# A change to a kernel

A Trainium2 kernel in Tile for eight cores. Each change is traced through the code before it is run; then its result is given, and at the end why.

## The inputs

From the reference program:

~~~python
kernel_name = 'mk_early_fusion_d1_tok_img768_r4_755968'
~~~

The reference program's inputs, by name, type and shape, before any split over the cores:

~~~text
x: bfloat16 [32, 64, 64, 3]
txt: bfloat16 [32, 32, 192]
L0_tok_W: bfloat16 [768, 192]
L0_tok_b: bfloat16 [192]
L0_tok_pos_emb: bfloat16 [16, 192]
L0_attn_Wq: bfloat16 [192, 192]
L0_attn_bq: bfloat16 [192]
L0_attn_Wk: bfloat16 [192, 192]
L0_attn_bk: bfloat16 [192]
L0_attn_Wv: bfloat16 [192, 192]
L0_attn_bv: bfloat16 [192]
L0_attn_Wo: bfloat16 [192, 192]
L0_attn_bo: bfloat16 [192]
L0_ffn_gate_w: bfloat16 [8, 192]
L0_ffn_w13: bfloat16 [8, 1024, 192]
L0_ffn_w2: bfloat16 [8, 192, 512]
L0_ffn_norm_w: bfloat16 [8, 192]
~~~

## The kernel

This version passes the check below.

~~~python
import numpy as np
import ml_dtypes
from concourse import mybir, bass
F32 = mybir.dt.float32
BF = mybir.dt.bfloat16
HF = mybir.dt.float16
U32 = mybir.dt.uint32
ALU = mybir.AluOpType
ACT = mybir.ActivationFunctionType
AX = mybir.AxisListType
CORES = ("core_a", "core_b", "hbm")
NEG = -1.0e30
def input_shard_spec():
    return {
        "x": (CORES, None, None, None),
        "txt": (CORES, None, None),
        "L0_ffn_w13": (CORES, None, None),
        "L0_ffn_w2": (CORES, None, None),
        "L0_ffn_norm_w": (CORES, None),
    }
def _consts():
    bf = ml_dtypes.bfloat16
    where = {}
    parts = []
    pos = [0]
    def add(name, arr, dt):
        n = arr.shape[1]
        a = np.zeros((128, n + (n % 2 if dt is not np.float32 else 0)), np.float32)
        a[: arr.shape[0], :n] = arr
        raw = np.ascontiguousarray(a.astype(dt)).view(np.float32)
        where[name] = (pos[0], raw.shape[1], n, dt)
        pos[0] += raw.shape[1]
        parts.append(raw)
    p = np.arange(96)
    inv = 1.0 / 10000.0 ** (np.arange(96, dtype=np.float32) * 2.0 / 192)
    ang = np.arange(48, dtype=np.float32)[:, None] * inv[None, :]
    cos, sin = np.cos(ang), np.sin(ang)
    cT = np.zeros((96, 2, 192), np.float32)
    sT = np.zeros((96, 2, 192), np.float32)
    for t in range(2):
        s = 2 * (p % 24) + t
        cT[:, t, 0::2] = cos[s]
        cT[:, t, 1::2] = cos[s]
        sT[:, t, 0::2] = -sin[s]
        sT[:, t, 1::2] = sin[s]
    add("identf", np.eye(96), np.float32)
    add("cos", cT.reshape(96, 384), np.float32)
    add("sin", sT.reshape(96, 384), np.float32)
    add("identh", np.eye(112), np.float16)
    idd = np.zeros((96, 112))
    idd[0:48, 0:48] = np.eye(48)
    idd[0:48, 64:112] = np.eye(48)
    add("identdup", idd, bf)
    q = np.arange(48)
    add("mask", np.where(q[None, :] > q[:, None], NEG, 0.0), bf)
    add("strict", (p[:, None] < p[None, :]).astype(np.float32), bf)
    add("incl", (p[:, None] <= p[None, :]).astype(np.float32), bf)
    add("ones", np.ones((96, 96)), bf)
    add("iota8", np.tile(np.arange(8.0), (96, 1)), np.float32)
    big = np.concatenate(parts, 1)
    sel = np.zeros((128, 2, 96))
    for b in range(4):
        for i in range(8):
            for t in range(2):
                sel[2 * i + t, t, b * 24 + i] = 1
                sel[16, t, b * 24 + i] = 1
    first = np.concatenate([np.eye(128), sel.reshape(128, 192)], 1).astype(bf)
    selt = np.zeros((8, 96, 8), np.float32)
    for pid in range(8):
        selt[pid, :, :pid] = 1.0
    return big, where, first, selt
def kernel(tc, ins, outs):
    nc = tc.nc
    out = outs[0]
    groups = [list(range(8))]
    big_np, where, first_np, selt_np = _consts()
    big_d = nc.inline_tensor(big_np, name="big_const")
    first_d = nc.inline_tensor(first_np, name="first_const")
    selt_d = nc.inline_tensor(selt_np, name="selt_const")
    V, A, G, T, S = nc.vector, nc.scalar, nc.gpsimd, nc.tensor, nc.sync
    with (
        tc.sbuf_pool(name="sb", bufs=1) as sb,
        tc.sbuf_pool(name="wk", bufs=3) as wk,
        tc.psum_pool(name="ph", bufs=1) as ph,
        tc.psum_pool(name="pb", bufs=5) as pb,
        tc.psum_pool(name="pw", bufs=2) as pw,
    ):
        def big(shape, dt=F32, name="big"):
            return pb.tile(shape, dt, tag="big", name=name)
        A.preload_act_table_set("natural_log_exp_and_others")
        xs = sb.tile([128, 384], BF, name="xs")
        S.dma_start(out=xs[:], in_=ins["x"][:].flatten().rearrange("(p f) -> p f", p=128))
        cf = sb.tile([128, 320], BF, name="cf")
        A.dma_start(out=cf[:], in_=first_d[:])
        tokw = sb.tile([96, 8, 192], BF, name="tokw")
        tokwd = ins["L0_tok_W"].rearrange("(j r) n -> r j n", r=96)
        S.dma_start(out=tokw[:, 0:4], in_=tokwd[:, 0:4])
        A.dma_start(out=tokw[:, 4:8], in_=tokwd[:, 4:8])
        wq = sb.tile([97, 2, 4, 192], BF, name="wq")
        for n, nm in enumerate(["q", "k", "v", "o"]):
            (S if n % 2 == 0 else A).dma_start(out=wq[0:96, :, n, :], in_=ins["L0_attn_W" + nm].rearrange("(c r) n -> r c n", r=96))
        cst = sb.tile([128, big_np.shape[1]], F32, name="cst")
        S.dma_start(out=cst[:], in_=big_d[:])
        w13n = sb.tile([128, 2, 4, 192], BF, name="w13n")
        A.dma_start(out=w13n[:], in_=ins["L0_ffn_w13"][0].rearrange("(f p c) d -> p f c d", f=2, c=4))
        w2n = sb.tile([96, 2, 512], BF, name="w2n")
        S.dma_start(out=w2n[:], in_=ins["L0_ffn_w2"][0].rearrange("(c r) h -> r c h", r=96))
        base = sb.tile([96, 2, 192], BF, name="base")
        V.memset(base[:], 0.0)
        posb = sb.tile([17, 192], BF, name="posb")
        G.dma_start(out=posb[0:16], in_=ins["L0_tok_pos_emb"][:])
        G.dma_start(out=posb[16:17], in_=ins["L0_tok_b"][:].unsqueeze(0))
        for b in range(4):
            G.dma_start(out=base[b * 24 + 8 : b * 24 + 24].rearrange("p t d -> p (t d)"),
                        in_=ins["txt"][b].rearrange("(i t) d -> i (t d)", t=2))
        for n, nm in enumerate(["q", "k", "v", "o"]):
            G.dma_start(out=wq[96:97, 1, n, :], in_=ins["L0_attn_b" + nm][:].unsqueeze(0))
        nw = sb.tile([96, 2], BF, name="nw")
        G.dma_start(out=nw[:], in_=ins["L0_ffn_norm_w"][0].rearrange("(c r) -> r c", r=96))
        gwn = sb.tile([8, 192], BF, name="gwn")
        G.dma_start(out=gwn[:], in_=ins["L0_ffn_gate_w"][:])
        selr = sb.tile([96, 8], F32, name="selr")
        pid = nc.gpsimd.partition_id()
        G.dma_start(out=selr[:], in_=selt_d[bass.ds(pid, 1)].squeeze(0))
        def C(name, p0, p1):
            o, w, n, dt = where[name]
            ap = cst[p0:p1, o : o + w]
            if dt is np.float16:
                ap = ap.bitcast(HF)
            elif dt is not np.float32:
                ap = ap.bitcast(BF)
            return ap[:, 0:n]
        ident = cf[:, 0:128]
        identh = C("identh", 0, 112)
        identf = C("identf", 0, 96)
        epsb = sb.tile([96, 1], F32, name="epsb")
        V.memset(epsb[:], 1e-5)
        xte = sb.tile([96, 8, 2, 4, 24], BF, name="xte")
        V.memset(xte[:], 0.0)
        hnT = sb.tile([97, 2, 192], HF, name="hnT")
        V.memset(hnT[96:97], 1.0)
        hnL = sb.tile([96, 2, 192], HF, name="hnL")
        oT = sb.tile([97, 2, 192], HF, name="oT")
        V.memset(oT[96:97], 1.0)
        qk = [sb.tile([96, 2, 12, 4, 16], HF, name=f"qk{t}") for t in range(2)]
        for t in range(2):
            V.memset(qk[t][:, :, :, 3, :], 0.0)
        v2 = sb.tile([128, 4, 6, 34], HF, name="v2")
        V.memset(v2[:], 0.0)
        V.memset(v2[0:48, :, :, 16], 1.0)
        V.memset(v2[64:112, :, :, 33], 1.0)
        Pm = [sb.tile([112, 12, 64], HF, name=f"Pm{p}") for p in range(2)]
        for p in range(2):
            V.memset(Pm[p][:, :, 48:64], 0.0)
        G.tensor_scalar(out=wq[0:96, :, 0, :], in0=wq[0:96, :, 0, :], scalar1=0.25, scalar2=None, op0=ALU.mult)
        G.tensor_scalar(out=wq[96:97, 1, 0, :], in0=wq[96:97, 1, 0, :], scalar1=0.25, scalar2=None, op0=ALU.mult)
        xv = sb.tile([128, 4, 2, 48], BF, name="xv")
        V.tensor_copy(out=xv[:], in_=xs[:].rearrange("p (a w f) -> p w a f", a=2, w=4))
        xT = big([96, 4, 128], BF, "xT")
        for w in range(4):
            T.transpose(xT[:, w, :], xv[:, w].rearrange("p a f -> p (a f)"), ident)
        for w in range(4):
            o = xte[:, :, w % 2, :, :].rearrange("p j b (h u) -> p j b h u", u=2)[:, :, :, 0:4, w // 2]
            i = xT[:, w, :].rearrange("p (b h j) -> p j b h", b=4, h=4)
            if w % 2 == 0:
                V.tensor_copy(out=o, in_=i)
            else:
                A.copy(out=o, in_=i)
        H = ph.tile([96, 2, 192], F32, name="H")
        ps = cf[0:17, 128:320].rearrange("p (t q) -> p t q", t=2)
        T.matmul(H[:], lhsT=ident[0:96, 0:96], rhs=base[:], start=True, stop=False, skip_group_check=True)
        for t in range(2):
            T.matmul(H[:, t, :], lhsT=ps[:, t, :], rhs=posb[:], start=False, stop=False, skip_group_check=True)
            for j in range(8):
                T.matmul(H[:, t, :], lhsT=xte[:, j, t].rearrange("p b i -> p (b i)"), rhs=tokw[:, j, :], start=False, stop=(j == 7), skip_group_check=True)
        def ln_stats(name):
            st = sb.tile([96, 2, 6], F32, name=name + "st")
            mv = sb.tile([96, 2, 2], F32, name=name + "mv")
            for t in range(2):
                V.bn_stats(out=st[:, t], in_=H[:, t])
            for t in range(2):
                V.bn_aggr(out=mv[:, t], in_=st[:, t])
            return mv
        mv1 = ln_stats("a")
        lnv1 = sb.tile([96, 2], F32, name="lnv1")
        rs1 = sb.tile([96, 2], F32, name="rs1")
        A.activation(out=lnv1[:], in_=mv1[:, :, 1], func=ACT.Ln, bias=epsb[:])
        A.activation(out=rs1[:], in_=lnv1[:], func=ACT.Exp, scale=-0.5)
        hn = sb.tile([96, 2, 192], F32, name="hn")
        hp = big([96, 2, 2, 96], F32, "hp")
        for t in range(2):
            V.tensor_scalar(out=hn[:, t], in0=H[:, t], scalar1=mv1[:, t, 0:1], scalar2=rs1[:, t : t + 1], op0=ALU.subtract, op1=ALU.mult)
            for c in range(2):
                T.transpose(hp[:, c, t, :], hn[:, t, c * 96 : c * 96 + 96], identf)
        for t in range(2):
            hi = hnT[0:96].rearrange("p c (q t) -> p c t q", t=2)[:, :, t]
            lo = hnL[:].rearrange("p c (q t) -> p c t q", t=2)[:, :, t]
            A.copy(out=hi, in_=hp[:, :, t])
            V.tensor_tensor(out=lo, in0=hp[:, :, t], in1=hi, op=ALU.subtract)
        qs = sb.tile([128, 6, 192], HF, name="qs")
        ks = sb.tile([128, 6, 192], HF, name="ks")
        for t in range(2):
            a = big([96, 2, 96, 2], F32, "a")
            af = a[:].rearrange("p n i u -> p (n i u)")
            for i, (src, c) in enumerate([(hnT, 0), (hnL, 0), (hnL, 1), (hnT, 1)]):
                kk = 97 if i == 3 else 96
                T.matmul(af, lhsT=src[0:kk, c].rearrange("p (q t) -> p t q", t=2)[:, t, :], rhs=wq[0:kk, c, 0:2, :], start=(i == 0), stop=(i == 3))
            t1 = wk.tile([96, 2, 96, 2], F32, name="t1")
            t2 = wk.tile([96, 2, 96, 2], F32, name="t2")
            cs = C("cos", 0, 96).rearrange("p (t i u) -> p t i u", t=2, u=2)[:, t]
            sn = C("sin", 0, 96).rearrange("p (t i u) -> p t i u", t=2, u=2)[:, t]
            V.tensor_tensor(out=t1[:].rearrange("p n i u -> p n (i u)"), in0=a[:].rearrange("p n i u -> p n (i u)"),
                            in1=cs.rearrange("p i u -> p (i u)").unsqueeze(1).to_broadcast([96, 2, 192]), op=ALU.mult)
            for u in range(2):
                V.tensor_tensor(out=t2[:, :, :, u], in0=a[:, :, :, 1 - u], in1=sn[:, :, u].unsqueeze(1).to_broadcast([96, 2, 96]), op=ALU.mult)
            r = wk.tile([96, 2, 12, 16], F32, name="r")
            V.tensor_tensor(out=r[:].rearrange("p n h d -> p (n h d)"), in0=t1[:].rearrange("p n i u -> p (n i u)"), in1=t2[:].rearrange("p n i u -> p (n i u)"), op=ALU.add)
            hl = qk[t]
            A.copy(out=hl[:, :, :, 0, :], in_=r[:])
            G.tensor_copy(out=hl[:, 0, :, 2, :], in_=hl[:, 0, :, 0, :])
            G.tensor_copy(out=hl[:, 1, :, 1, :], in_=hl[:, 1, :, 0, :])
            V.tensor_tensor(out=hl[:, 0, :, 1, :], in0=r[:, 0], in1=hl[:, 0, :, 0, :], op=ALU.subtract)
            V.tensor_tensor(out=hl[:, 1, :, 2, :], in0=r[:, 1], in1=hl[:, 1, :, 0, :], op=ALU.subtract)
            for n, dst in enumerate([qs, ks]):
                tp = big([128, 6, 96], HF, "tp")
                for g in range(6):
                    T.transpose(tp[:, g, :], hl[:, n, 2 * g : 2 * g + 2].rearrange("p h s d -> p (h s d)"), identh[0:96, 0:96])
                o = dst[:].rearrange("p g (q t) -> p g t q", t=2)[:, :, t]
                (V.tensor_copy if n == 0 else A.copy)(out=o, in_=tp[:])
        vp = big([112, 4, 96], F32, "vp")
        for b in range(4):
            for par in range(2):
                for c in range(2):
                    kk = 96 + c
                    T.matmul(vp[64 * par : 64 * par + 48, b, :], lhsT=hnT[0:kk, c, b * 48 : b * 48 + 48],
                             rhs=wq[0:kk, c, 2, :].rearrange("p (g u d) -> p u g d", u=2, d=16)[:, par], start=(c == 0), stop=(c == 1))
        for par in range(2):
            A.copy(out=v2[64 * par : 64 * par + 48, :, :, 17 * par : 17 * par + 16], in_=vp[64 * par : 64 * par + 48].rearrange("p b (g d) -> p b g d", d=16))
        identdup = C("identdup", 0, 96)
        maskb = C("mask", 0, 96).unsqueeze(1).to_broadcast([96, 6, 48])
        for p in range(2):
            sc = [big([112, 6, 48], F32, "s") for _ in range(2)]
            for par in range(2):
                T.matmul(sc[par][:], lhsT=identdup, rhs=maskb, start=True, stop=False, skip_group_check=True)
            for par in range(2):
                for bb in range(2):
                    b = 2 * p + bb
                    for g in range(6):
                        T.matmul(sc[par][64 * bb : 64 * bb + 48, g, :], lhsT=qs[64 * par : 64 * par + 64, g, b * 48 : b * 48 + 48],
                                 rhs=ks[64 * par : 64 * par + 64, g, b * 48 : b * 48 + 48], start=False, stop=True, skip_group_check=True)
                mn = wk.tile([112, 6], F32, name="mn")
                V.tensor_reduce(out=mn[:], in_=sc[par][:], axis=AX.X, op=ALU.max, negate=True)
                for g in range(6):
                    A.activation(out=Pm[p][:, 2 * g + par, 0:48], in_=sc[par][:, g, :], func=ACT.Exp, bias=mn[:, g : g + 1])
            pt = big([128, 6, 112], HF, "pt")
            for g in range(6):
                T.transpose(pt[:, g, :], Pm[p][:, 2 * g : 2 * g + 2, :].rearrange("p h k -> p (h k)"), identh)
            PT = wk.tile([128, 6, 112], HF, name="PT")
            V.tensor_copy(out=PT[:, 0:3], in_=pt[:, 0:3])
            A.copy(out=PT[:, 3:6], in_=pt[:, 3:6])
            o = big([112, 12, 17], F32, "o")
            for g in range(6):
                for bb in range(2):
                    mm = 64 if bb == 0 else 48
                    T.matmul(o[64 * bb : 64 * bb + mm, 2 * g : 2 * g + 2, :], lhsT=PT[:, g, 64 * bb : 64 * bb + mm], rhs=v2[:, 2 * p + bb, g, :], start=True, stop=True)
            rec = wk.tile([112, 12], F32, name="rec")
            V.reciprocal(out=rec[:], in_=o[:, :, 16])
            on = wk.tile([112, 12, 16], HF, name="on")
            V.tensor_tensor(out=on[:], in0=o[:, :, 0:16], in1=rec[:].unsqueeze(2).to_broadcast([112, 12, 16]), op=ALU.mult)
            po = big([96, 2, 112], HF, "po")
            for c in range(2):
                T.transpose(po[:, c, :], on[:, 6 * c : 6 * c + 6, :].rearrange("p h d -> p (h d)"), identh)
            for bb in range(2):
                b = 2 * p + bb
                (V.tensor_copy if bb == 0 else A.copy)(out=oT[0:96, :, b * 48 : b * 48 + 48], in_=po[:, :, 64 * bb : 64 * bb + 48])
        nwf = sb.tile([96, 2], F32, name="nwf")
        wm13 = sb.tile([96, 2, 1024], BF, name="wm13")
        wm2 = sb.tile([128, 768], BF, name="wm2")
        wall13 = sb.tile([96, 8, 2048], BF, name="wall13")
        wall2 = sb.tile([128, 8, 768], BF, name="wall2")
        with tc.high_priority():
            V.tensor_copy(out=nwf[:], in_=nw[:])
            for c in range(2):
                pA = pw.tile([96, 8, 128], BF, tag="w", name="pA")
                for f in range(8):
                    T.transpose(pA[:, f, :], w13n[:, f // 4, f % 4, c * 96 : c * 96 + 96], ident)
                A.activation(out=wm13[:, c], in_=pA[:].rearrange("p f n -> p (f n)"), func=ACT.Copy, scale=nwf[:, c : c + 1])
            pC = pw.tile([128, 4, 192], BF, tag="w", name="pC")
            for c in range(4):
                for d in range(2):
                    T.transpose(pC[:, c, d * 96 : d * 96 + 96], w2n[:, d, :].rearrange("p (h c) -> p h c", c=4)[:, :, c], ident[0:96, 0:96])
            A.copy(out=wm2[:], in_=pC[:].rearrange("p c n -> p (c n)"))
            with tc.collective(replica_groups=groups, shared_outs=[wall13[:], wall2[:]], sems=2) as cc:
                inc = cc.remote_dma_broadcast_einops(wall13[:], wm13[:].rearrange("p c n -> p (c n)"), remote_sem=cc.sems[0], repeat="R p c -> S p R c")
                inc2 = cc.remote_dma_broadcast_einops(wall2[:], wm2[:], remote_sem=cc.sems[1], repeat="R p c -> S p R c")
                cc.wait_inc(cc.sems[0], inc, acquire=[wall13[:]])
                cc.wait_inc(cc.sems[1], inc2, acquire=[wall2[:]])
        pG = pw.tile([96, 2, 8], BF, tag="w", name="pG")
        for c in range(2):
            T.transpose(pG[:, c, :], gwn[:, c * 96 : c * 96 + 96], ident[0:8, 0:8])
        gT = sb.tile([96, 2, 8], F32, name="gT")
        V.tensor_copy(out=gT[:], in_=pG[:])
        for t in range(2):
            for c in range(2):
                kk = 96 + c
                T.matmul(H[:, t, :], lhsT=oT[0:kk, c].rearrange("p (q t) -> p t q", t=2)[:, t, :], rhs=wq[0:kk, c, 3, :], start=False, stop=(c == 1), skip_group_check=True)
        mv2 = ln_stats("b")
        vv = sb.tile([96, 2, 2], F32, name="vv")
        V.tensor_scalar(out=vv[:, 0], in0=mv2[:, :, 1], scalar1=1.0 + 2.5e-7, scalar2=2.5e-12, op0=ALU.mult, op1=ALU.add)
        V.tensor_scalar(out=vv[:, 1], in0=mv2[:, :, 1], scalar1=1e-5, scalar2=None, op0=ALU.add)
        lv = sb.tile([96, 2, 2], F32, name="lv")
        A.activation(out=lv[:], in_=vv[:], func=ACT.Ln)
        zs = sb.tile([96, 2], F32, name="zs")
        A.activation(out=zs[:], in_=lv[:, 0], func=ACT.Exp, scale=-0.5)
        dl = sb.tile([96, 2], F32, name="dl")
        G.tensor_tensor(out=dl[:], in0=lv[:, 0], in1=lv[:, 1], op=ALU.subtract)
        ir = sb.tile([96, 2], F32, name="ir")
        A.activation(out=ir[:], in_=dl[:], func=ACT.Exp, scale=0.5)
        hir = sb.tile([96, 2], F32, name="hir")
        G.tensor_scalar(out=hir[:], in0=ir[:], scalar1=0.5, scalar2=None, op0=ALU.mult)
        z = sb.tile([96, 2, 192], F32, name="z")
        for t in range(2):
            V.tensor_scalar(out=z[:, t], in0=H[:, t], scalar1=mv2[:, t, 0:1], scalar2=zs[:, t : t + 1], op0=ALU.subtract, op1=ALU.mult)
        zp = big([96, 2, 2, 96], F32, "zp")
        for t in range(2):
            for c in range(2):
                T.transpose(zp[:, c, t, :], z[:, t, c * 96 : c * 96 + 96], identf)
        zb = sb.tile([96, 2, 192], BF, name="zb")
        V.tensor_copy(out=zb[:], in_=zp[:].rearrange("p k t q -> p k (t q)"))
        zf = sb.tile([96, 2, 192], F32, name="zf")
        V.tensor_copy(out=zf[:], in_=zp[:].rearrange("p k t q -> p k (t q)"))
        m8 = sb.tile([96, 2, 8], F32, name="m8")
        i8 = sb.tile([96, 2, 8], U32, name="i8")
        lg = big([96, 2, 8], F32, "lg")
        for t in range(2):
            for c in range(2):
                T.matmul(lg[:, t], lhsT=zf[:, c, t * 96 : t * 96 + 96], rhs=gT[:, c, :], start=(c == 0), stop=(c == 1))
        for t in range(2):
            V.max(out=m8[:, t], in_=lg[:, t])
            V.max_index(out=i8[:, t], in_max=m8[:, t], in_values=lg[:, t])
        ixf = sb.tile([96, 2, 2], F32, name="ixf")
        V.tensor_copy(out=ixf[:], in_=i8[:, :, 0:2])
        oh = sb.tile([96, 2, 2, 8], F32, name="oh")
        V.tensor_tensor(out=oh[:].rearrange("p t k e -> p (t k) e"),
                        in0=C("iota8", 0, 96).unsqueeze(1).to_broadcast([96, 4, 8]),
                        in1=ixf[:].rearrange("p t k -> p (t k)").unsqueeze(2).to_broadcast([96, 4, 8]), op=ALU.is_equal)
        mk = sb.tile([96, 2, 8], BF, name="mk")
        V.tensor_tensor(out=mk[:], in0=oh[:, :, 0], in1=oh[:, :, 1], op=ALU.add)
        pos = big([96, 3, 8], F32, "pos")
        strict, incl, ones = C("strict", 0, 96), C("incl", 0, 96), C("ones", 0, 96)
        T.matmul(pos[:, 2], lhsT=ones, rhs=mk[:, 0], start=True, stop=False)
        T.matmul(pos[:, 2], lhsT=ones, rhs=mk[:, 1], start=False, stop=True)
        for t in range(2):
            T.matmul(pos[:, t], lhsT=(strict if t == 0 else incl), rhs=mk[:, 0], start=True, stop=False)
            T.matmul(pos[:, t], lhsT=strict, rhs=mk[:, 1], start=False, stop=True)
        cnt = sb.tile([96, 8], F32, name="cnt")
        V.tensor_copy(out=cnt[:], in_=pos[:, 2])
        lpos = sb.tile([96, 2, 8], F32, name="lpos")
        V.tensor_copy(out=lpos[:], in_=pos[:, 0:2])
        call = sb.tile([96, 8, 8], F32, name="call")
        with tc.collective(replica_groups=groups, shared_outs=[call[:]], sems=1) as cc:
            inc = cc.remote_dma_broadcast_einops(call[:], cnt[:], remote_sem=cc.sems[0], repeat="R p c -> S p R c")
            cc.wait_inc(cc.sems[0], inc, acquire=[call[:]])
        df = sb.tile([96, 2], F32, name="df")
        V.tensor_tensor(out=df[:], in0=m8[:, :, 0], in1=m8[:, :, 1], op=ALU.subtract)
        V.tensor_tensor(out=df[:], in0=df[:], in1=hir[:], op=ALU.mult)
        th = sb.tile([96, 2], F32, name="th")
        A.activation(out=th[:], in_=df[:], func=ACT.Tanh)
        w12 = sb.tile([96, 2, 2], F32, name="w12")
        V.tensor_scalar(out=w12[:, :, 0], in0=th[:], scalar1=0.5, scalar2=0.5, op0=ALU.mult, op1=ALU.add)
        V.tensor_scalar(out=w12[:, :, 1], in0=th[:], scalar1=-0.5, scalar2=0.5, op0=ALU.mult, op1=ALU.add)
        tw = sb.tile([96, 2, 2, 8], F32, name="tw")
        V.tensor_tensor(out=tw[:].rearrange("p t k e -> p (t k) e"), in0=oh[:].rearrange("p t k e -> p (t k) e"),
                        in1=w12[:].rearrange("p t k -> p (t k)").unsqueeze(2).to_broadcast([96, 4, 8]), op=ALU.mult)
        cw0 = sb.tile([96, 2, 8], F32, name="cw0")
        V.tensor_tensor(out=cw0[:], in0=tw[:, :, 0], in1=tw[:, :, 1], op=ALU.add)
        bsel = sb.tile([96, 8, 8], F32, name="bsel")
        V.tensor_tensor(out=bsel[:], in0=call[:], in1=selr[:].unsqueeze(2).to_broadcast([96, 8, 8]), op=ALU.mult)
        bs = sb.tile([96, 8], F32, name="bs")
        V.tensor_reduce(out=bs[:], in_=bsel[:].rearrange("p r e -> p e r"), axis=AX.X, op=ALU.add)
        V.tensor_tensor(out=lpos[:], in0=lpos[:], in1=bs[:].unsqueeze(1).to_broadcast([96, 2, 8]), op=ALU.add)
        cw = sb.tile([96, 2, 8], F32, name="cw")
        V.scalar_tensor_tensor(out=cw[:], in0=lpos[:], scalar=480.0, in1=cw0[:], op0=ALU.is_lt, op1=ALU.mult)
        sw = sb.tile([96, 2], F32, name="sw")
        V.tensor_reduce(out=sw[:], in_=cw[:], axis=AX.X, op=ALU.add)
        V.tensor_tensor(out=sw[:], in0=sw[:], in1=ir[:], op=ALU.mult)
        acc = sb.tile([96, 2, 192], F32, name="acc")
        for t in range(2):
            V.scalar_tensor_tensor(out=acc[:, t], in0=z[:, t], scalar=sw[:, t : t + 1], in1=H[:, t], op0=ALU.mult, op1=ALU.add)
        mine = sb.tile([96, 2, 192], BF, name="mine")
        for e in range(8):
            y = pw.tile([96, 2, 192], F32, tag="w", name="y")
            a = wk.tile([128, 4, 192], BF, name="a")
            for hf in range(2):
                g = big([128, 2, 192], F32, "g")
                u = big([128, 2, 192], F32, "u")
                for ci in range(2):
                    for dst, f in ((g, 0), (u, 4)):
                        c = f + hf * 2 + ci
                        for k in range(2):
                            T.matmul(dst[:, ci], lhsT=wall13[:, e, k * 1024 + c * 128 : k * 1024 + c * 128 + 128], rhs=zb[:, k], start=(k == 0), stop=(k == 1))
                sg = wk.tile([128, 2, 192], BF, name="sg")
                A.activation(out=sg[:], in_=g[:], func=ACT.Silu)
                V.tensor_tensor(out=a[:, 2 * hf : 2 * hf + 2], in0=sg[:], in1=u[:], op=ALU.mult)
            for t in range(2):
                for c in range(4):
                    T.matmul(y[:, t], lhsT=a[:, c, t * 96 : t * 96 + 96], rhs=wall2[:, e, c * 192 : c * 192 + 192], start=(c == 0), stop=(c == 3))
            for t in range(2):
                V.scalar_tensor_tensor(out=(mine if e == 7 else acc)[:, t], in0=y[:, t], scalar=cw[:, t, e : e + 1], in1=acc[:, t], op0=ALU.mult, op1=ALU.add)
        every = sb.tile([96, 8, 384], BF, name="every")
        with tc.collective(replica_groups=groups, shared_outs=[every[:]], sems=1) as cc:
            inc = cc.remote_dma_broadcast_einops(every[:], mine[:].rearrange("p t d -> p (t d)"), remote_sem=cc.sems[0], repeat="R p c -> S p R c")
            cc.wait_inc(cc.sems[0], inc, acquire=[every[:]])
        S.dma_start(out=out[:].flatten().rearrange("(r p f) -> p r f", r=8, p=96), in_=every[:])
~~~

## The check

Each version is built for the chip and then run in the instruction-level simulator with its race detector on. The run must end, and the outputs must be finite and agree with the reference within bounds. A version can fail by a data race, a semaphore race, a deadlock, NaN or inf, wrong values, a read of memory that it has not written, or a refusal by the build. The simulator fills memory that was never written with NaN and refuses most reads of bytes that still belong to an earlier tile. Tile gives a tile its slot at its first write; tiles of one tag take their slots in the order in which the code first writes them, while other ready work may be reordered; a deadlock over slots is found when the kernel is built.

## Change 1, to the kernel above

~~~diff
--- before.py
+++ after.py
@@ -34,37 +34,28 @@
     p = np.arange(96)
     inv = 1.0 / 10000.0 ** (np.arange(96, dtype=np.float32) * 2.0 / 192)
     ang = np.arange(48, dtype=np.float32)[:, None] * inv[None, :]
-    cos, sin = np.cos(ang), np.sin(ang)
-    cT = np.zeros((96, 2, 192), np.float32)
-    sT = np.zeros((96, 2, 192), np.float32)
-    for t in range(2):
-        s = 2 * (p % 24) + t
-        cT[:, t, 0::2] = cos[s]
-        cT[:, t, 1::2] = cos[s]
-        sT[:, t, 0::2] = -sin[s]
-        sT[:, t, 1::2] = sin[s]
-    add("identf", np.eye(96), np.float32)
-    add("cos", cT.reshape(96, 384), np.float32)
-    add("sin", sT.reshape(96, 384), np.float32)
-    add("identh", np.eye(112), np.float16)
-    idd = np.zeros((96, 112))
-    idd[0:48, 0:48] = np.eye(48)
-    idd[0:48, 64:112] = np.eye(48)
+    s = 2 * (p % 24)[:, None] + np.arange(2)[None, :]
+    add("cos", np.cos(ang)[s].reshape(96, 192), np.float32)
+    add("sin", np.sin(ang)[s].reshape(96, 192), np.float32)
+    q = np.arange(48)
+    idd = np.zeros((48, 112))
+    idd[:, 0:48] = np.eye(48)
+    idd[:, 64:112] = np.eye(48)
     add("identdup", idd, bf)
-    q = np.arange(48)
     add("mask", np.where(q[None, :] > q[:, None], NEG, 0.0), bf)
+    add("maskT", np.where(q[:, None] > q[None, :], NEG, 0.0), bf)
+    blk = np.zeros((112, 112))
+    blk[0:48, 0:64] = 1
+    blk[64:112, 64:112] = 1
+    add("blk", blk, np.float16)
+    add("delta", idd.T, np.float16)
     add("strict", (p[:, None] < p[None, :]).astype(np.float32), bf)
     add("incl", (p[:, None] <= p[None, :]).astype(np.float32), bf)
-    add("ones", np.ones((96, 96)), bf)
     add("iota8", np.tile(np.arange(8.0), (96, 1)), np.float32)
     big = np.concatenate(parts, 1)
-    sel = np.zeros((128, 2, 96))
-    for b in range(4):
-        for i in range(8):
-            for t in range(2):
-                sel[2 * i + t, t, b * 24 + i] = 1
-                sel[16, t, b * 24 + i] = 1
-    first = np.concatenate([np.eye(128), sel.reshape(128, 192)], 1).astype(bf)
+    perm = np.zeros((128, 96))
+    perm[p, (p % 4) * 24 + p // 4] = 1
+    first = np.concatenate([np.eye(128), perm], 1).astype(bf)
     selt = np.zeros((8, 96, 8), np.float32)
     for pid in range(8):
         selt[pid, :, :pid] = 1.0
@@ -90,29 +81,28 @@
         A.preload_act_table_set("natural_log_exp_and_others")
         xs = sb.tile([128, 384], BF, name="xs")
         S.dma_start(out=xs[:], in_=ins["x"][:].flatten().rearrange("(p f) -> p f", p=128))
-        cf = sb.tile([128, 320], BF, name="cf")
-        A.dma_start(out=cf[:], in_=first_d[:])
-        tokw = sb.tile([96, 8, 192], BF, name="tokw")
+        first = sb.tile([128, 224], BF, name="first")
+        A.dma_start(out=first[:], in_=first_d[:])
+        ident, perm = first[:, 0:128], first[0:96, 128:224]
+        tokw = sb.tile([97, 8, 192], BF, name="tokw")
         tokwd = ins["L0_tok_W"].rearrange("(j r) n -> r j n", r=96)
-        S.dma_start(out=tokw[:, 0:4], in_=tokwd[:, 0:4])
-        A.dma_start(out=tokw[:, 4:8], in_=tokwd[:, 4:8])
+        S.dma_start(out=tokw[0:96, 0:4], in_=tokwd[:, 0:4])
+        A.dma_start(out=tokw[0:96, 4:8], in_=tokwd[:, 4:8])
+        base = sb.tile([96, 2, 192], BF, name="base")
+        S.dma_start(out=base[32:96].rearrange("p t d -> p (t d)"), in_=ins["txt"][:].rearrange("b (i t) d -> i b (t d)", t=2))
+        A.dma_start(out=base[0:32].rearrange("p t d -> p (t d)"),
+                    in_=ins["L0_tok_pos_emb"].rearrange("(i t) d -> i (t d)", t=2).unsqueeze(1).to_broadcast([8, 4, 384]))
         wq = sb.tile([97, 2, 4, 192], BF, name="wq")
         for n, nm in enumerate(["q", "k", "v", "o"]):
             (S if n % 2 == 0 else A).dma_start(out=wq[0:96, :, n, :], in_=ins["L0_attn_W" + nm].rearrange("(c r) n -> r c n", r=96))
         cst = sb.tile([128, big_np.shape[1]], F32, name="cst")
-        S.dma_start(out=cst[:], in_=big_d[:])
+        S.dma_start(out=cst[:, 0:384], in_=big_d[:, 0:384])
         w13n = sb.tile([128, 2, 4, 192], BF, name="w13n")
         A.dma_start(out=w13n[:], in_=ins["L0_ffn_w13"][0].rearrange("(f p c) d -> p f c d", f=2, c=4))
         w2n = sb.tile([96, 2, 512], BF, name="w2n")
         S.dma_start(out=w2n[:], in_=ins["L0_ffn_w2"][0].rearrange("(c r) h -> r c h", r=96))
-        base = sb.tile([96, 2, 192], BF, name="base")
-        V.memset(base[:], 0.0)
-        posb = sb.tile([17, 192], BF, name="posb")
-        G.dma_start(out=posb[0:16], in_=ins["L0_tok_pos_emb"][:])
-        G.dma_start(out=posb[16:17], in_=ins["L0_tok_b"][:].unsqueeze(0))
-        for b in range(4):
-            G.dma_start(out=base[b * 24 + 8 : b * 24 + 24].rearrange("p t d -> p (t d)"),
-                        in_=ins["txt"][b].rearrange("(i t) d -> i (t d)", t=2))
+        A.dma_start(out=cst[:, 384:], in_=big_d[:, 384:])
+        G.dma_start(out=tokw[96:97, 7], in_=ins["L0_tok_b"][:].unsqueeze(0))
         for n, nm in enumerate(["q", "k", "v", "o"]):
             G.dma_start(out=wq[96:97, 1, n, :], in_=ins["L0_attn_b" + nm][:].unsqueeze(0))
         nw = sb.tile([96, 2], BF, name="nw")
@@ -130,49 +120,49 @@
             elif dt is not np.float32:
                 ap = ap.bitcast(BF)
             return ap[:, 0:n]
-        ident = cf[:, 0:128]
-        identh = C("identh", 0, 112)
-        identf = C("identf", 0, 96)
+        xte = sb.tile([97, 8, 2, 4, 24], BF, name="xte")
+        V.memset(xte[:], 0.0)
+        V.memset(xte[96:97, :, :, :, 0:8], 1.0)
         epsb = sb.tile([96, 1], F32, name="epsb")
         V.memset(epsb[:], 1e-5)
-        xte = sb.tile([96, 8, 2, 4, 24], BF, name="xte")
-        V.memset(xte[:], 0.0)
         hnT = sb.tile([97, 2, 192], HF, name="hnT")
         V.memset(hnT[96:97], 1.0)
         hnL = sb.tile([96, 2, 192], HF, name="hnL")
-        oT = sb.tile([97, 2, 192], HF, name="oT")
+        oT = sb.tile([97, 2, 2, 96], HF, name="oT")
         V.memset(oT[96:97], 1.0)
         qk = [sb.tile([96, 2, 12, 4, 16], HF, name=f"qk{t}") for t in range(2)]
         for t in range(2):
             V.memset(qk[t][:, :, :, 3, :], 0.0)
-        v2 = sb.tile([128, 4, 6, 34], HF, name="v2")
-        V.memset(v2[:], 0.0)
+        v2 = sb.tile([112, 2, 12, 17], HF, name="v2")
         V.memset(v2[0:48, :, :, 16], 1.0)
-        V.memset(v2[64:112, :, :, 33], 1.0)
-        Pm = [sb.tile([112, 12, 64], HF, name=f"Pm{p}") for p in range(2)]
+        V.memset(v2[64:112, :, :, 16], 1.0)
+        PT = [sb.tile([112, 6, 2, 64], HF, name=f"PT{p}") for p in range(2)]
         for p in range(2):
-            V.memset(Pm[p][:, :, 48:64], 0.0)
-        G.tensor_scalar(out=wq[0:96, :, 0, :], in0=wq[0:96, :, 0, :], scalar1=0.25, scalar2=None, op0=ALU.mult)
-        G.tensor_scalar(out=wq[96:97, 1, 0, :], in0=wq[96:97, 1, 0, :], scalar1=0.25, scalar2=None, op0=ALU.mult)
+            V.memset(PT[p][:, :, :, 48:64], 0.0)
+        ones96 = sb.tile([96, 96], BF, name="ones96")
+        V.memset(ones96[:], 1.0)
         xv = sb.tile([128, 4, 2, 48], BF, name="xv")
         V.tensor_copy(out=xv[:], in_=xs[:].rearrange("p (a w f) -> p w a f", a=2, w=4))
         xT = big([96, 4, 128], BF, "xT")
         for w in range(4):
             T.transpose(xT[:, w, :], xv[:, w].rearrange("p a f -> p (a f)"), ident)
         for w in range(4):
-            o = xte[:, :, w % 2, :, :].rearrange("p j b (h u) -> p j b h u", u=2)[:, :, :, 0:4, w // 2]
+            o = xte[0:96, :, w % 2, :, 0:8].rearrange("p j b (h u) -> p j b h u", u=2)[:, :, :, :, w // 2]
             i = xT[:, w, :].rearrange("p (b h j) -> p j b h", b=4, h=4)
             if w % 2 == 0:
                 V.tensor_copy(out=o, in_=i)
             else:
                 A.copy(out=o, in_=i)
+        identf = sb.tile([96, 96], F32, name="identf")
+        V.tensor_copy(out=identf[:], in_=ident[0:96, 0:96])
+        identh = sb.tile([112, 112], HF, name="identh")
+        V.tensor_copy(out=identh[:], in_=ident[0:112, 0:112])
         H = ph.tile([96, 2, 192], F32, name="H")
-        ps = cf[0:17, 128:320].rearrange("p (t q) -> p t q", t=2)
-        T.matmul(H[:], lhsT=ident[0:96, 0:96], rhs=base[:], start=True, stop=False, skip_group_check=True)
-        for t in range(2):
-            T.matmul(H[:, t, :], lhsT=ps[:, t, :], rhs=posb[:], start=False, stop=False, skip_group_check=True)
+        T.matmul(H[:], lhsT=perm, rhs=base[:], start=True, stop=False, skip_group_check=True)
+        for t in range(2):
             for j in range(8):
-                T.matmul(H[:, t, :], lhsT=xte[:, j, t].rearrange("p b i -> p (b i)"), rhs=tokw[:, j, :], start=False, stop=(j == 7), skip_group_check=True)
+                kk = 97 if j == 7 else 96
+                T.matmul(H[:, t, :], lhsT=xte[0:kk, j, t].rearrange("p b i -> p (b i)"), rhs=tokw[0:kk, j, :], start=False, stop=(j == 7), skip_group_check=True)
         def ln_stats(name):
             st = sb.tile([96, 2, 6], F32, name=name + "st")
             mv = sb.tile([96, 2, 2], F32, name=name + "mv")
@@ -187,92 +177,103 @@
         A.activation(out=lnv1[:], in_=mv1[:, :, 1], func=ACT.Ln, bias=epsb[:])
         A.activation(out=rs1[:], in_=lnv1[:], func=ACT.Exp, scale=-0.5)
         hn = sb.tile([96, 2, 192], F32, name="hn")
-        hp = big([96, 2, 2, 96], F32, "hp")
-        for t in range(2):
+        for t in range(2):
+            hp = big([96, 2, 96], F32, "hp")
             V.tensor_scalar(out=hn[:, t], in0=H[:, t], scalar1=mv1[:, t, 0:1], scalar2=rs1[:, t : t + 1], op0=ALU.subtract, op1=ALU.mult)
             for c in range(2):
-                T.transpose(hp[:, c, t, :], hn[:, t, c * 96 : c * 96 + 96], identf)
-        for t in range(2):
+                T.transpose(hp[:, c, :], hn[:, t, c * 96 : c * 96 + 96], identf[:])
             hi = hnT[0:96].rearrange("p c (q t) -> p c t q", t=2)[:, :, t]
             lo = hnL[:].rearrange("p c (q t) -> p c t q", t=2)[:, :, t]
-            A.copy(out=hi, in_=hp[:, :, t])
-            V.tensor_tensor(out=lo, in0=hp[:, :, t], in1=hi, op=ALU.subtract)
+            A.copy(out=hi, in_=hp[:])
+            V.tensor_tensor(out=lo, in0=hp[:], in1=hi, op=ALU.subtract)
         qs = sb.tile([128, 6, 192], HF, name="qs")
         ks = sb.tile([128, 6, 192], HF, name="ks")
+        aa = []
         for t in range(2):
             a = big([96, 2, 96, 2], F32, "a")
-            af = a[:].rearrange("p n i u -> p (n i u)")
-            for i, (src, c) in enumerate([(hnT, 0), (hnL, 0), (hnL, 1), (hnT, 1)]):
-                kk = 97 if i == 3 else 96
-                T.matmul(af, lhsT=src[0:kk, c].rearrange("p (q t) -> p t q", t=2)[:, t, :], rhs=wq[0:kk, c, 0:2, :], start=(i == 0), stop=(i == 3))
+            aa.append(a)
+            for i, (src, c) in enumerate([(hnT, 0), (hnT, 1), (hnL, 0), (hnL, 1)]):
+                kk = 97 if i == 1 else 96
+                T.matmul(a[:].rearrange("p n i u -> p (n i u)"), lhsT=src[0:kk, c].rearrange("p (q t) -> p t q", t=2)[:, t, :], rhs=wq[0:kk, c, 0:2, :], start=(i == 0), stop=(i == 3))
+        vp = big([112, 2, 192], F32, "vp")
+        for p in range(2):
+            for bb in range(2):
+                b = 2 * p + bb
+                for c in range(2):
+                    kk = 96 + c
+                    T.matmul(vp[64 * bb : 64 * bb + 48, p, :], lhsT=hnT[0:kk, c, b * 48 : b * 48 + 48], rhs=wq[0:kk, c, 2, :], start=(c == 0), stop=(c == 1))
+        rr = []
+        for t in range(2):
+            a = aa[t]
             t1 = wk.tile([96, 2, 96, 2], F32, name="t1")
             t2 = wk.tile([96, 2, 96, 2], F32, name="t2")
-            cs = C("cos", 0, 96).rearrange("p (t i u) -> p t i u", t=2, u=2)[:, t]
-            sn = C("sin", 0, 96).rearrange("p (t i u) -> p t i u", t=2, u=2)[:, t]
-            V.tensor_tensor(out=t1[:].rearrange("p n i u -> p n (i u)"), in0=a[:].rearrange("p n i u -> p n (i u)"),
-                            in1=cs.rearrange("p i u -> p (i u)").unsqueeze(1).to_broadcast([96, 2, 192]), op=ALU.mult)
-            for u in range(2):
-                V.tensor_tensor(out=t2[:, :, :, u], in0=a[:, :, :, 1 - u], in1=sn[:, :, u].unsqueeze(1).to_broadcast([96, 2, 96]), op=ALU.mult)
-            r = wk.tile([96, 2, 12, 16], F32, name="r")
-            V.tensor_tensor(out=r[:].rearrange("p n h d -> p (n h d)"), in0=t1[:].rearrange("p n i u -> p (n i u)"), in1=t2[:].rearrange("p n i u -> p (n i u)"), op=ALU.add)
-            hl = qk[t]
-            A.copy(out=hl[:, :, :, 0, :], in_=r[:])
-            G.tensor_copy(out=hl[:, 0, :, 2, :], in_=hl[:, 0, :, 0, :])
-            G.tensor_copy(out=hl[:, 1, :, 1, :], in_=hl[:, 1, :, 0, :])
-            V.tensor_tensor(out=hl[:, 0, :, 1, :], in0=r[:, 0], in1=hl[:, 0, :, 0, :], op=ALU.subtract)
-            V.tensor_tensor(out=hl[:, 1, :, 2, :], in0=r[:, 1], in1=hl[:, 1, :, 0, :], op=ALU.subtract)
+            r = wk.tile([96, 2, 96, 2], F32, name="r")
+            rr.append(r)
+            cs, sn = (C(nm, 0, 96).rearrange("p (t i) -> p t i", t=2)[:, t].unsqueeze(1).unsqueeze(3).to_broadcast([96, 2, 96, 2]) for nm in ("cos", "sin"))
+            V.tensor_tensor(out=t1[:], in0=a[:], in1=cs, op=ALU.mult)
+            V.tensor_tensor(out=t2[:], in0=a[:], in1=sn, op=ALU.mult)
+            V.tensor_tensor(out=r[:, :, :, 0], in0=t1[:, :, :, 0], in1=t2[:, :, :, 1], op=ALU.subtract)
+            V.tensor_tensor(out=r[:, :, :, 1], in0=t1[:, :, :, 1], in1=t2[:, :, :, 0], op=ALU.add)
+            rv = r[:].rearrange("p n (h i) u -> p n h (i u)", h=12)
+            for n in range(2):
+                hw = qk[t][:, n, :, 0:3:2, :] if n == 0 else qk[t][:, n, :, 0:2, :]
+                A.copy(out=hw, in_=rv[:, n].unsqueeze(2).to_broadcast([96, 12, 2, 16]))
+        for t in range(2):
+            rv = rr[t][:].rearrange("p n (h i) u -> p n h (i u)", h=12)
             for n, dst in enumerate([qs, ks]):
+                hl = qk[t][:, n]
+                V.tensor_tensor(out=hl[:, :, 1 + n, :], in0=rv[:, n], in1=hl[:, :, 0, :], op=ALU.subtract)
                 tp = big([128, 6, 96], HF, "tp")
                 for g in range(6):
-                    T.transpose(tp[:, g, :], hl[:, n, 2 * g : 2 * g + 2].rearrange("p h s d -> p (h s d)"), identh[0:96, 0:96])
+                    T.transpose(tp[:, g, :], hl[:, 2 * g : 2 * g + 2].rearrange("p h s d -> p (h s d)"), identh[0:96, 0:96])
                 o = dst[:].rearrange("p g (q t) -> p g t q", t=2)[:, :, t]
                 (V.tensor_copy if n == 0 else A.copy)(out=o, in_=tp[:])
-        vp = big([112, 4, 96], F32, "vp")
-        for b in range(4):
+        for bb in range(2):
+            A.copy(out=v2[64 * bb : 64 * bb + 48, :, :, 0:16], in_=vp[64 * bb : 64 * bb + 48].rearrange("p b (h d) -> p b h d", d=16))
+        identdup, blk = C("identdup", 0, 48), C("blk", 0, 112)
+        delta = C("delta", 0, 112).unsqueeze(1).to_broadcast([112, 6, 48])
+        mask = [C(nm, 0, 48).unsqueeze(1).to_broadcast([48, 6, 48]) for nm in ("mask", "maskT")]
+        def scores(p, par, tr):
+            s = big([112, 6, 48], F32, "s")
+            T.matmul(s[:], lhsT=identdup, rhs=mask[tr], start=True, stop=False, skip_group_check=True)
+            l, r = (ks, qs) if tr else (qs, ks)
+            for bb in range(2):
+                b = 2 * p + bb
+                for g in range(6):
+                    T.matmul(s[64 * bb : 64 * bb + 48, g, :], lhsT=l[64 * par : 64 * par + 64, g, b * 48 : b * 48 + 48],
+                             rhs=r[64 * par : 64 * par + 64, g, b * 48 : b * 48 + 48], start=False, stop=True, skip_group_check=True)
+            return s
+        for p in range(2):
+            R = []
             for par in range(2):
-                for c in range(2):
-                    kk = 96 + c
-                    T.matmul(vp[64 * par : 64 * par + 48, b, :], lhsT=hnT[0:kk, c, b * 48 : b * 48 + 48],
-                             rhs=wq[0:kk, c, 2, :].rearrange("p (g u d) -> p u g d", u=2, d=16)[:, par], start=(c == 0), stop=(c == 1))
-        for par in range(2):
-            A.copy(out=v2[64 * par : 64 * par + 48, :, :, 17 * par : 17 * par + 16], in_=vp[64 * par : 64 * par + 48].rearrange("p b (g d) -> p b g d", d=16))
-        identdup = C("identdup", 0, 96)
-        maskb = C("mask", 0, 96).unsqueeze(1).to_broadcast([96, 6, 48])
+                s = scores(p, par, 0)
+                mn = wk.tile([112, 6], F32, name="mn")
+                V.tensor_reduce(out=mn[:], in_=s[:], axis=AX.X, op=ALU.max, negate=True)
+                R.append(wk.tile([112, 6, 48], HF, name="R"))
+                V.tensor_tensor(out=R[par][:], in0=delta, in1=mn[:].unsqueeze(2).to_broadcast([112, 6, 48]), op=ALU.mult)
+            for par in range(2):
+                s = scores(p, par, 1)
+                T.matmul(s[:], lhsT=blk, rhs=R[par][:], start=False, stop=True, skip_group_check=True)
+                A.activation(out=PT[p][:, :, par, 0:48], in_=s[:], func=ACT.Exp, scale=0.25)
         for p in range(2):
-            sc = [big([112, 6, 48], F32, "s") for _ in range(2)]
-            for par in range(2):
-                T.matmul(sc[par][:], lhsT=identdup, rhs=maskb, start=True, stop=False, skip_group_check=True)
-            for par in range(2):
-                for bb in range(2):
-                    b = 2 * p + bb
-                    for g in range(6):
-                        T.matmul(sc[par][64 * bb : 64 * bb + 48, g, :], lhsT=qs[64 * par : 64 * par + 64, g, b * 48 : b * 48 + 48],
-                                 rhs=ks[64 * par : 64 * par + 64, g, b * 48 : b * 48 + 48], start=False, stop=True, skip_group_check=True)
-                mn = wk.tile([112, 6], F32, name="mn")
-                V.tensor_reduce(out=mn[:], in_=sc[par][:], axis=AX.X, op=ALU.max, negate=True)
-                for g in range(6):
-                    A.activation(out=Pm[p][:, 2 * g + par, 0:48], in_=sc[par][:, g, :], func=ACT.Exp, bias=mn[:, g : g + 1])
-            pt = big([128, 6, 112], HF, "pt")
-            for g in range(6):
-                T.transpose(pt[:, g, :], Pm[p][:, 2 * g : 2 * g + 2, :].rearrange("p h k -> p (h k)"), identh)
-            PT = wk.tile([128, 6, 112], HF, name="PT")
-            V.tensor_copy(out=PT[:, 0:3], in_=pt[:, 0:3])
-            A.copy(out=PT[:, 3:6], in_=pt[:, 3:6])
             o = big([112, 12, 17], F32, "o")
-            for g in range(6):
+            for h in range(12):
                 for bb in range(2):
                     mm = 64 if bb == 0 else 48
-                    T.matmul(o[64 * bb : 64 * bb + mm, 2 * g : 2 * g + 2, :], lhsT=PT[:, g, 64 * bb : 64 * bb + mm], rhs=v2[:, 2 * p + bb, g, :], start=True, stop=True)
+                    T.matmul(o[64 * bb : 64 * bb + mm, h, :], lhsT=PT[p][64 * bb : 64 * bb + 48, h // 2, h % 2, 0:mm], rhs=v2[64 * bb : 64 * bb + 48, p, h, :], start=True, stop=True)
             rec = wk.tile([112, 12], F32, name="rec")
             V.reciprocal(out=rec[:], in_=o[:, :, 16])
             on = wk.tile([112, 12, 16], HF, name="on")
             V.tensor_tensor(out=on[:], in0=o[:, :, 0:16], in1=rec[:].unsqueeze(2).to_broadcast([112, 12, 16]), op=ALU.mult)
             po = big([96, 2, 112], HF, "po")
             for c in range(2):
-                T.transpose(po[:, c, :], on[:, 6 * c : 6 * c + 6, :].rearrange("p h d -> p (h d)"), identh)
+                T.transpose(po[:, c, :], on[:, 6 * c : 6 * c + 6, :].rearrange("p h d -> p (h d)"), identh[:])
             for bb in range(2):
                 b = 2 * p + bb
-                (V.tensor_copy if bb == 0 else A.copy)(out=oT[0:96, :, b * 48 : b * 48 + 48], in_=po[:, :, 64 * bb : 64 * bb + 48])
+                for t in range(2):
+                    (V.tensor_copy if t == 0 else A.copy)(
+                        out=oT[0:96, :, t, b * 24 : b * 24 + 24],
+                        in_=po[:, :, 64 * bb : 64 * bb + 48].rearrange("p c (i t) -> p c t i", t=2)[:, :, t])
         nwf = sb.tile([96, 2], F32, name="nwf")
         wm13 = sb.tile([96, 2, 1024], BF, name="wm13")
         wm2 = sb.tile([128, 768], BF, name="wm2")
@@ -303,7 +304,7 @@
         for t in range(2):
             for c in range(2):
                 kk = 96 + c
-                T.matmul(H[:, t, :], lhsT=oT[0:kk, c].rearrange("p (q t) -> p t q", t=2)[:, t, :], rhs=wq[0:kk, c, 3, :], start=False, stop=(c == 1), skip_group_check=True)
+                T.matmul(H[:, t, :], lhsT=oT[0:kk, c, t], rhs=wq[0:kk, c, 3, :], start=False, stop=(c == 1), skip_group_check=True)
         mv2 = ln_stats("b")
         vv = sb.tile([96, 2, 2], F32, name="vv")
         V.tensor_scalar(out=vv[:, 0], in0=mv2[:, :, 1], scalar1=1.0 + 2.5e-7, scalar2=2.5e-12, op0=ALU.mult, op1=ALU.add)
@@ -316,6 +317,7 @@
         G.tensor_tensor(out=dl[:], in0=lv[:, 0], in1=lv[:, 1], op=ALU.subtract)
         ir = sb.tile([96, 2], F32, name="ir")
         A.activation(out=ir[:], in_=dl[:], func=ACT.Exp, scale=0.5)
+        A.preload_act_table_set("silu_and_others")
         hir = sb.tile([96, 2], F32, name="hir")
         G.tensor_scalar(out=hir[:], in0=ir[:], scalar1=0.5, scalar2=None, op0=ALU.mult)
         z = sb.tile([96, 2, 192], F32, name="z")
@@ -347,7 +349,7 @@
         mk = sb.tile([96, 2, 8], BF, name="mk")
         V.tensor_tensor(out=mk[:], in0=oh[:, :, 0], in1=oh[:, :, 1], op=ALU.add)
         pos = big([96, 3, 8], F32, "pos")
-        strict, incl, ones = C("strict", 0, 96), C("incl", 0, 96), C("ones", 0, 96)
+        strict, incl, ones = C("strict", 0, 96), C("incl", 0, 96), ones96[:]
         T.matmul(pos[:, 2], lhsT=ones, rhs=mk[:, 0], start=True, stop=False)
         T.matmul(pos[:, 2], lhsT=ones, rhs=mk[:, 1], start=False, stop=True)
         for t in range(2):
~~~

### Trace

1. The hunks, in order.
 - Constants: cos and sin shrink to [96,192]. `idd` loses its zero rows and becomes [48,112]. `maskT`, `blk` and `delta` are new, and `perm` replaces `sel`.
 - Loads: `first`, a 97-row `tokw`, `base` by two DMAs, and `cst` split at column 384.
 - Memsets: `xte` row 96, `v2` as [112,2,12,17], `PT` as [112,6,2,64], and `ones96`. The 0.25 scaling of `wq` goes.
 - Embedding: `perm` matmul into `H`, with the bias folded into j=7.
 - LN and q/k: `hp` per t, `vp` moved earlier, rotation with broadcast tables, hi/lo slots rewritten.
 - Attention: scores computed twice, the second time transposed. The row maximum returns through `blk`, Exp goes straight into `PT`, and `o` is built per head.
 - Tail: `oT` is split by t, a table preload is added, and `ones` is taken from `ones96`.

2. Does `base` land in the right rows? Text row p = 32+4i+b goes through `perm[p, (p % 4) * 24 + p // 4]`. For i=0, b=0, p=32 maps to 8. For i=15, b=3, p=95 maps to 72+23=95. Position row p=4i+b maps to 24b+i. Together the two DMAs write all 96 partitions. The sources have shape [16,4,384] and [8,4,384] against [64,384] and [32,384]. The element counts agree, but whether the builder accepts the differing ranks is not printed.

3. Is the bias added once? `V.memset(xte[96:97, :, :, :, 0:8], 1.0)` follows the full zeroing, and only j=7 uses kk=97. `tokw[96:97, 7]` is the DMA'd bias. Text slots 8:24 keep zero in row 96. The single use is right.

4. Rotation: for u=0, r = a0·cos − a1·sin. For u=1, r = a1·cos + a0·sin. This matches the old signed table. Columns 0:384 of `cst` hold cos and sin exactly, 192+192, and the rest arrives in the second DMA.

5. Hi/lo slots: q uses `0:3:2`, so slots 0 and 2 hold hi and slot 1 holds lo. k has hi in 0 and 1, and lo in slot 2. The dot product is hi·hi + lo·hi + hi·lo, and slot 3 is zeroed. This is the same sum as before.

6. Tag `big`, five slots. The first writes run xT, hp, hp, a, a, then vp in the slot xT leaves. tp0 and tp1 can take the hp slots, and tp2 and tp3 the two `a` slots once `t1` and `t2` have read them. The first `s` can take vp's slot after the `v2` copies, which do not depend on `s`. No cycle appears.

7. Scores, p=0, par=0. `identdup` [48,112] with `mask` writes all 112 rows, and rows 48:64 get 0 because those `idd` columns are zero. Hence `mn` is finite everywhere. `R` = delta·mn, and its rows 48:64 are 0.

8. Transposed pass: out[k,q] = score + maskT + Σ blk·R. For key rows 0:48 the sum picks mn[q] of the same batch, and rows 64:112 likewise. `scale=0.25` on (score − max) equals the removed prescale. The fp16 rounding of `mn` cancels in the normalisation. Masked entries become exp(−huge)=0.

9. Row tiles in that bank: is there a collision? The mask matmul uses SBUF rows 0:48, while par=1 scores use rows 64:128 into the same bank and quadrants. The old `identdup` spanned 96 rows. The Trainium skill's PSUM page warns that TensorE writes from different row tiles into one bank × quadrant can collide. Its measurement is for row tiles of one tiling mode, and here M is 112 against 48, so the case is not exactly the measured one. This stays a real possibility. In `o`, bb=0 and bb=1 also use different row tiles, but their output quadrants differ (0–63 against 64–111).

10. Denominators. `V.memset(PT[p][:, :, :, 48:64], 0.0)` zeroes the last axis of `PT`, and the Exp fills only `[:, :, par, 0:48]`. In the new layout partitions are keys and that last axis is the query. For bb=0, `mm = 64`, so the stationary operand is `PT[p][0:48, h // 2, h % 2, 0:64]`, and its columns 48:64 are zero. Output rows 48:64 of `o` are therefore Σ 0·v2 = 0 in all 17 columns, for h=0, a middle h=6 and h=11 alike.

11. Did the old code give zero there? No: old zeros padded the key axis, while query rows 48:64 of `Pm` held exp(0)=1 in 48 key columns, so column 16 was 48. The padding has moved from keys to queries.

12. What reads those rows? `V.reciprocal(out=rec[:], in_=o[:, :, 16])` covers all 112 partitions, so rows 48:64 give 1/0 = inf. `V.tensor_tensor(out=on[:], ... op=ALU.mult)` then forms 0·inf = NaN in `on` rows 48:64. Nothing between the two replaces those rows.

13. Do they reach the output? `T.transpose(po[:, c, :], ..., identh[:])` takes all 112 rows. The skill's TensorE page gives a transpose as in.T @ identity. As a product, NaN·0 puts NaN into every column of `po`, then `oT`, `H` and all outputs. If the transpose passes data through, NaN sits only in columns 48:64, which the copies `64 * bb : 64 * bb + 48` skip. Even then inf and NaN arise on the way.

14. Remaining places. `oT` column b·24+i with t matches H's row order. `v2` column 16 is set to 1 on both key blocks, and `ones96` is memset before use. `silu_and_others` is only a table preload: Tanh follows it, and loads before activations are placed by the compiler.

15. Weighing: the zero denominators occur on every schedule, for both values of p. The row-tile overlap of step 9 is possible, and earlier in time, but less certain. The forecast is inf and NaN from the reciprocal on padded query rows.

Verdict before the run: it produces NaN or inf (chance of passing: 14 in 100).

### Result

The version produced NaN or inf.

~~~text
concourse.bass_interp.WorkerFailure: Worker process crashed during simulation: 1 (exit code 1), 2 (exit code 1), 3 (exit code 1), 4 (exit code 1), 5 (exit code 1), 6 (exit code 1), 7 (exit code 1), 8 (exit code 1)
Worker 1 raised bass_rust.NonfiniteError: rec_462 has 3072 nonfinite elements, 14.285714285714285%
(The other workers' errors are in this exception's `raised`, and on stderr.)
~~~

## Trying a fix

Steps 10 to 12 found it. The printed 14.285714% is 16 of 112 partitions, rows 48:64 of `rec`; 3072 is 16·12·16, the count through its broadcast operand in the `on` multiply. Padding queries need a nonzero denominator: filling `PT` with 1.0 gives 48.

~~~diff
--- before.py
+++ after.py
@@ -139,5 +139,5 @@
         PT = [sb.tile([112, 6, 2, 64], HF, name=f"PT{p}") for p in range(2)]
         for p in range(2):
-            V.memset(PT[p][:, :, :, 48:64], 0.0)
+            V.memset(PT[p][:, :, :, 48:64], 1.0)
         ones96 = sb.tile([96, 96], BF, name="ones96")
         V.memset(ones96[:], 1.0)
~~~

Column 16 of `o` rows 48:64 becomes 48 for every head and both `p`, so `rec` and `on` are finite there, and the `po` copies drop those rows. No tile, slot or instruction is added. What may still fail is an fp16 overflow in the unread key rows 48:64 of `PT`, or, behind the first fault, wrong values in the later tail. The rotation, masks and `oT` order check out. Chance of passing: 82 in 100.

The patched version passed the check.

The run confirms that sixteen padding queries with a sum of 48 let the program finish with accepted values; the patched version was not run on a chip. The patch cures the fault and gives up nothing of the change. The fp16 overflow that the forecast feared in key rows 48:64 of `PT` did not stop the run, and no other printed place needs the same mend.

## Why change 1 failed

The rule that decides the case: a row that exists only as padding still needs a finite value wherever arithmetic such as this multiply reads it, because the check stops at a non-finite one. The rule comes from the check's text and the message; the zero sums come from the code.

Before the change the padding lay on the key axis of `Pm`, and its padded query rows held exp(0)=1 over 48 keys, so their denominators were never zero.

On a chip the bad rows feed only discarded columns of `po` if the transpose moves data unchanged, and then only the checker objects. No run shows which way the transpose behaves.

The trace in hindsight. The forecast before the run of change 1 was right, and steps 10 to 12 decided it. That run stopped at `rec`, so it does not show the NaN in `on` that step 12 derives.

Step 2 left open the differing DMA ranks. The build accepted them, since the program ran and the patched version passed.

Step 9 named a possible row-tile collision between `identdup` on rows 0:48 and the par=1 scores on rows 64:128. The patched version has the same lines and passed in the simulator, which does not settle the question for a chip.

Step 13 rested on two alternatives about the transpose. Neither run settles them: the first stopped before it, and the patched version brings it finite rows.

To carry over. When a change transposes a padded tile, check which axis the padding now lies on, and recompute the denominators of the padded output rows before a reciprocal that covers every row.
